# Layer-normed causal attention plus fp8-rounded linear layer with residual

A Trainium2 kernel in raw Bass, and a series of changes to it. Each change is traced through the code, then its result is given.

The kernel walks eight batches in steps numbered -1 to 9, and each engine's queue runs its own step function over neighbouring batches. PE computes the score products, the value products into `pso`, the projections and the transposes, with banks `A` and `B` shared in a fixed order through `take`. ACT evacuates PSUM and takes the exponentials into `probs`, Pool applies the causal mask, splits q and k and rounds the linear layer's input, and DVE does the maxima, the clipping, the normalisation and the final sums. The DMA queue gathers the bf16 parts of q and k into `q_stack` and `k_stack` and stores the output. Counting semaphores, most of them raised a fixed number of times per batch, order reads and writes between and within queues.

## The inputs

The reference program's inputs, by name, type and shape:

~~~text
L0_attn_x: float32 [8, 256, 256]
L0_attn_Wqkv: float32 [256, 768]
L0_attn_bqkv: float32 [768]
L0_attn_Wo: float32 [256, 256]
L0_attn_bo: float32 [256]
L0_ffn_weight: float8_e4m3fn [256, 256]
L0_ffn_weight_scale: float32 []
L0_ffn_input_scale: bfloat16 []
~~~

## The kernel

This version passes the check below. Parts that the changes do not touch are left out, as marked.

~~~python
from contextlib import ExitStack
import concourse.bass as bass
from concourse import mybir
ALU = mybir.AluOpType
ACT = mybir.ActivationFunctionType
AX_X = mybir.AxisListType.X
BF16 = mybir.dt.bfloat16
FP16 = mybir.dt.float16
F32 = mybir.dt.float32
I32 = mybir.dt.int32
U8 = mybir.dt.uint8
U16 = mybir.dt.uint16
P = 128
B = 8
S = 256
D = 256
H = 16
HD = D // H
TB = S // P
KT = D // P
HALF = H // 2
SLOTS = 6
EPS = 1e-5
SCALE = HD ** -0.5
MASKED = -10000.0 / SCALE
FP8_MAX = 448.0
PARTS = 3
Q_ROWS = (0, 0, 1, 0, 1, 2)
K_ROWS = (0, 1, 0, 2, 1, 0)
BLOCKS = len(Q_ROWS)
PROD = HD * BLOCKS
STACKS = 3
FIXED_ROWS = 32
ROW_MAX = PROD
ROW_MASK = PROD + PARTS
MB = 5
MASK_ROWS = -(-P // MB)
K_SOFT = PROD + PARTS
K_MAX = ROW_MASK + MASK_ROWS
G = 2.0 ** 24
MASK_C = 16.0
NVC = HD + 1
USES = {
# ... lines 44 to 46 left out
EARLY = B - 2
USES_BEFORE = {"A": [("k", 0), ("k", 1)], "B": [("xT", 0), ("q", 0), ("xT", 1), ("q", 1), ("v", 0)]}
FIRST, LAST = -1, B + 1
class Step:
    def __init__(self, n):
        self.n, self.like, self.par = n, n, n % 2
    def has(self, off):
        return 0 <= self.like + off < B
    def uses(self, bank):
        uses = [(who, off) for who, off in USES[bank]
                if self.has(off) and (who, self.like + off) not in USES_BEFORE[bank]]
        if bank == "A" and self.like == EARLY + 1:
            uses.remove(("max_h1", 0))
        return uses
    def does(self, name):
        return name in [who for bank in "AB" for who, _ in self.uses(bank)]
    def use_before(self, bank, name):
# ... lines 64 to 71 left out
        return USES_BEFORE[bank][-1]
def all_steps(eng, run):
    for n in range(FIRST, LAST + 1):
        run(Step(n))
def wait(eng, sem, value):
    if value > 0:
        eng.wait_ge(sem, value)
def build(nc, x, wqkv, bqkv, wo, bo, w8, w8_scale, in_scale, out):
    ctx = ExitStack()
    with ctx:
        def sb(name, shape, dt=F32):
            return ctx.enter_context(nc.sbuf_tensor(name, shape, dt))
        def psum(name, shape, dt=F32):
            return ctx.enter_context(nc.psum_tensor(name, shape, dt))
        def sem(name):
            return ctx.enter_context(nc.semaphore(name))
# ... lines 88 to 116 left out
        NT = B * TB
# ... lines 118 to 131 left out
        x_exp = sb("x_exp", [P, KT, S])
        x_big = sb("x_big", [P, 2, KT, S])
        x_sum = sb("x_sum", [P, KT, S])
        xq = sb("xq", [P, 2, KT, S], BF16)
        parts = {qk: sb(f"{qk}_parts", [P, 2, PARTS, KT, S], BF16) for qk in "qk"}
        rest = {qk: sb(f"{qk}_rest", [P, KT, S]) for qk in "qk"}
        q_stack = sb("q_stack", [P, STACKS, H, S], BF16)
        k_stack = sb("k_stack", [P, STACKS, H, S], BF16)
        v_sb = sb("v_sb", [P, 2, TB, H, 32])
        row_max = sb("row_max", [P, 2, TB, HALF])
        neg = sb("neg", [P, 2, TB, PARTS, HALF])
        masked_keys = sb("masked_keys", [P, TB])
        row_number = sb("row_number", [P, 1])
        e_arg = sb("e_arg", [P, 2, TB, HALF])
        e_sb = sb("e_sb", [P, 2, TB, H])
        max_rows = sb("max_rows", [PARTS * HALF, 2, S], BF16)
        probs = sb("probs", [P, 2, 1024])
        o_raw = sb("o_raw", [P, 2, 2, S])
        o_masked = sb("o_masked", [P, TB, H, NVC])
        o_sum = sb("o_sum", [P, 2, H, NVC])
        o_den = sb("o_den", [P, 2, H])
        o_tok = sb("o_tok", [P, 2, TB, P])
        oT = sb("oT", [P, 2, KT, S])
        xb = sb("xb", [P, TB, D])
        y1 = sb("y1", [P, 2, TB, D])
        y = sb("y", [P, 2, TB, D])
# ... lines 158 to 160 left out
        bank = {"A": psum("bankA", [P, 512]), "B": psum("bankB", [P, 512])}
        x_landed = [sem(f"x{g}_landed") for g in range(3)]
        w_landed, bqk_landed, ffn_landed = sem("w_landed"), sem("bqk_landed"), sem("ffn_landed")
        wv_landed, proj_landed = sem("wv_landed"), sem("proj_landed")
# ... lines 165 to 169 left out
        v_ones_ready = sem("v_ones_ready")
        bias_mm, bv_T_ready, out_bias_ready = sem("bias_mm"), sem("bv_T_ready"), sem("out_bias_ready")
        std_ready = sem("std_ready")
        dve_chain, w8_mm, w8T_ready = sem("dve_chain"), sem("w8_mm"), sem("w8T_ready")
        w8_ready = sem("w8_ready")
        xn_ready, xT_mm, xT_ready = sem("xn_ready"), sem("xT_mm"), sem("xT_ready")
        q_mm, k_mm, v_mm = sem("q_mm"), sem("k_mm"), sem("v_mm")
        part1_ready, rest_ready = sem("part1_ready"), sem("rest_ready")
        part2_ready, split_ready = sem("part2_ready"), sem("split_ready")
        stack_landed = [sem(f"stack{i}_landed") for i in range(STACKS)]
        v_ready = sem("v_ready")
        ph1_mm, max_done = sem("ph1_mm"), sem("max_done")
        neg_step, max_mm, max_rows_ready = sem("neg_step"), sem("max_mm"), sem("max_rows_ready")
        max_landed = [sem(f"max_landed{h}") for h in range(2)]
        e_ready = sem("e_ready")
        causal_part = sem("causal_part")
        ph2_mm, exp_done, causal_done, pv_mm = sem("ph2_mm"), sem("exp_done"), sem("causal_done"), sem("pv_mm")
        o_raw_ready, o_mm, suffix_mm = sem("o_raw_ready"), sem("o_mm"), sem("suffix_mm")
        masked_ready, norm_step = sem("masked_ready"), sem("norm_step")
        oT_mm, oT_ready = sem("oT_mm"), sem("oT_ready")
        quant_dve, quant_pool = sem("quant_dve"), sem("quant_pool")
        ffn_mm, xb_ready, y1_ready = sem("ffn_mm"), sem("xb_ready"), sem("y1_ready")
        proj_mm, y_ready = sem("proj_mm"), sem("y_ready")
        out_landed = [sem(f"out_landed{p}") for p in range(2)]
        read = {"xT": (xT_ready, 1, 1), "q": (rest_ready, 2, 1), "k": (rest_ready, 2, 2),
                "v": (v_ready, 1, 1), "max_h0": (max_rows_ready, 2, 1), "max_h1": (max_rows_ready, 2, 2),
                "suffix": (masked_ready, 2, 2),
                "o0": (norm_step, 6, 1), "o1": (norm_step, 6, 4),
                "norm_o0": (oT_ready, 2, 1), "norm_o1": (oT_ready, 2, 2),
                "ffn": (y1_ready, 1, 1), "proj": (y_ready, 1, 1)}
        FIXED_DMAS = 2
        BLOCK_DMAS = 2 * BLOCKS
        WARM_UP = 18
        NEG = 4
        CONSTS = 3
        X_GROUPS = ((0, TB), (TB, 2 * TB), (2 * TB, B * TB))
        def stack_full(b):
            turns = b // STACKS
            return 16 * (FIXED_DMAS + BLOCK_DMAS * (turns + 1) + turns)
        def split(eng, b, par, qk):
            j = "qk".index(qk)
            pt, r = parts[qk], rest[qk]
            wait(eng, rest_ready, 2 * b + j + 1)
            eng.tensor_scalar(pt[:, par, 1], r[:], 1.0, 1.0, ALU.mult, ALU.mult).then_inc(part2_ready, 1)
            wait(eng, part2_ready, 2 * b + j + 1)
            eng.tensor_tensor(pt[:, par, 2], r[:], pt[:, par, 1], ALU.subtract).then_inc(split_ready, 1)
        def upper(words):
            return words.bitcast(BF16)[..., 1::2]
        def neg_cols(half, t):
            return upper(neg[:, half, t].rearrange("p r h -> p (r h)"))
        x_tok = x.rearrange("b (t p) d -> p (b t) d", p=P)
        block = ctx.enter_context(nc.Block())
        @block.sync
        def _(sp):
            def load_x(g):
                lo, hi = X_GROUPS[g]
                sp.dma_start(x_all[:, lo:hi, :], x_tok[:, lo:hi, :]).then_inc(x_landed[g], 16)
            def fixed_in_stack(i):
                for dst, rows in ((k_stack, fixed_k), (q_stack, fixed_q)):
                    sp.dma_start(dst[ROW_MAX:ROW_MAX + FIXED_ROWS, i],
                                 rows[:].rearrange("r t p -> r (t p)").unsqueeze(1).to_broadcast([FIXED_ROWS, H, S])
                                 ).then_inc(stack_landed[i], 16)
            for par in range(2):
# ... lines 233 to 251 left out
            def blocks(b, qk, part):
                stack = (q_stack, k_stack)["qk".index(qk)]
                for i, held in enumerate((Q_ROWS, K_ROWS)["qk".index(qk)]):
                    if held == part:
                        sp.dma_start(stack[i:PROD:BLOCKS, b % STACKS].rearrange("d (h o) t -> d h (o t)", o=2),
                                     parts[qk][:, b % 2, part].rearrange("p o t -> p (o t)")
                                     ).then_inc(stack_landed[b % STACKS], 16)
            def to_stack(b):
                if b >= STACKS:
                    sp.wait_ge(ph2_mm, SLOTS * (b - STACKS + 1))
                    sp.dma_start(q_stack[ROW_MAX:ROW_MASK, b % STACKS],
                                 fixed_q[0:PARTS].rearrange("r t p -> r (t p)").unsqueeze(1).to_broadcast([PARTS, H, S])
# ... lines 264 to 267 left out
                for j, qk in enumerate("qk"):
                    sp.wait_ge(part2_ready, 2 * b + j + 1)
                    blocks(b, qk, 1)
                    sp.wait_ge(split_ready, 2 * b + j + 1)
                    blocks(b, qk, 2)
            def max_to_stack(b, par, half):
                wait(sp, max_rows_ready, 2 * b + half + 1)
                sp.dma_start(q_stack[ROW_MAX:ROW_MASK, b % STACKS, HALF * half:HALF * half + HALF, :],
                             max_rows[:, half, :]).then_inc(max_landed[half], 16)
            def run(st):
                n, p = st.n, st.par
                if st.like == EARLY + 1:
                    max_to_stack(n, p, 1)
                if st.has(-2):
                    wait(sp, y_ready, n - 1)
                    sp.dma_start(out[n - 2].rearrange("(t p) d -> p t d", p=P),
                                 y[:, p]).then_inc(out_landed[p], 16)
                if st.does("max_h1"):
                    max_to_stack(n, p, 1)
                if st.does("xT"):
                    to_stack(n + 2)
                if st.has(1):
                    max_to_stack(n + 1, 1 - p, 0)
# ... lines 291 to 299 left out
        def _(pool):
            steps = [0]
            def link(ins):
                steps[0] += 1
                ins.then_inc(pool_chain, 1)
                pool.wait_ge(pool_chain, steps[0])
            pool.memset(ident[:], 0.0)
# ... lines 307 to 316 left out
            for j in range(MB):
# ... lines 318 to 322 left out
                if j < MB - 1:
                    link(ins)
            ins.then_inc(const_ready, 1)
            pool.affine_select(out=later[:], in_=later[:], compare_op=ALU.is_gt, fill=0.0,
                               base=0, pattern=[[-1, P]], channel_multiplier=1).then_inc(const_ready, 1)
            link(pool.memset(neg_floor[:], -MASKED))
            pool.affine_select(out=neg_floor[:, TB - 1], in_=neg_floor[:, TB - 1], compare_op=ALU.not_equal,
                               fill=3.0e38, base=-(P - 1), pattern=[[0, HALF]],
                               channel_multiplier=1).then_inc(floor_ready, 1)
            pool.memset(v_sb[:], 1.0).then_inc(v_ones_ready, 1)
            pool.wait_ge(floor_ready, 1)
            pool.wait_ge(v_ones_ready, 1)
            def causal(b, i):
                c = SLOTS * b + i
                wait(pool, exp_done, c + 1)
                pr = probs[:, i % 2, :]
                if i % 3 < 2:
                    v, heads = pr.rearrange("p (h t) -> p h t", h=4)[:, :, 0:P], 4
                else:
                    v, heads = pr.rearrange("p (h t) -> p h t", h=HALF), HALF
                for lo in range(0, heads, 2):
                    ins = pool.affine_select(out=v[:, lo:lo + 2], in_=v[:, lo:lo + 2], compare_op=ALU.is_ge, fill=0.0,
                                             base=0, pattern=[[0, 2], [1, P]], channel_multiplier=-1)
                    if lo + 2 < heads:
                        ins.then_inc(causal_part, 1)
                ins.then_inc(causal_done, 1)
            def round_x(b, par):
                wait(pool, quant_dve, 4 * b + 4)
                pool.tensor_tensor(x_sum[:], x_clip[:, par], x_big[:, par], ALU.add).then_inc(quant_pool, 1)
                wait(pool, quant_pool, 2 * b + 1)
                wait(pool, ffn_mm, b - 1)
                pool.tensor_tensor(xq[:, par], x_sum[:], x_big[:, par], ALU.subtract).then_inc(quant_pool, 1)
            def residual(b):
                wait(pool, y1_ready, b)
                pool.tensor_tensor(xb[:], x_all[:, TB * b:TB * b + TB, :],
                                   out_bias[:].unsqueeze(1).to_broadcast([P, TB, D]),
                                   ALU.add).then_inc(xb_ready, 1)
            def run(st):
                n, p = st.n, st.par
                if st.has(0):
                    causal(n, 0)
                    causal(n, 1)
                    if st.like == 0:
                        round_x(0, 0)
                        pool.wait_ge(out_bias_ready, 1)
                        for g in range(3):
                            pool.wait_ge(x_landed[g], 16)
                        residual(0)
                    causal(n, 2)
                if st.does("xT"):
                    split(pool, n + 2, p, "q")
                    split(pool, n + 2, p, "k")
                if st.has(0):
                    causal(n, 3)
                if st.has(1) and st.like > FIRST:
                    round_x(n + 1, 1 - p)
                if st.has(0):
                    causal(n, 4)
                if st.has(1) and st.like > FIRST:
                    residual(n + 1)
                if st.has(0):
                    causal(n, 5)
            pool.wait_ge(split_ready, 2)
            for qk in "qk":
                split(pool, 1, 1, qk)
            all_steps(pool, run)
        @block.scalar
        def _(act):
            def square_roots(g):
                lo, hi = X_GROUPS[g]
                act.wait_ge(init_dve, 2 * g + 1)
                act.activation(std[:, lo:hi], var_eps[:, lo:hi], ACT.Sqrt).then_inc(std_ready, 1)
            def exponentials(st, b, i):
                c = SLOTS * b + i
                act.wait_ge(ph2_mm, c + 1)
                wait(act, pv_mm, c - 1)
                ps = ps1 if st.like == B - 1 and i % 2 else ps2
                act.activation(probs[:, i % 2, :], ps[:], ACT.Exp, scale=SCALE).then_inc(exp_done, 1)
            def part1(b, par, qk, bk):
                j = "qk".index(qk)
                act.wait_ge((q_mm, k_mm)[j], b + 1)
                if b >= 2:
                    act.wait_ge(stack_landed[(b - 2) % STACKS], stack_full(b - 2))
                for half in range(2):
                    ins = act.activation(parts[qk][:, par, 0, half, :], bank[bk][:, half * S:half * S + S],
                                         ACT.Identity, bias=bqk_col[:, 2 * half + j:2 * half + j + 1])
                ins.then_inc(part1_ready, 1)
            def values_out(b, par):
                act.wait_ge(v_mm, b + 1)
                wait(act, pv_mm, SLOTS * (b - 1))
                wait(act, suffix_mm, b - 1)
                act.activation(v_sb[:, par, :, :, 0:HD], bank["B"][:].rearrange("p (t h d) -> p t h d", t=TB, h=H),
                               ACT.Copy).then_inc(v_ready, 1)
            def o_out(b, half):
                c = 2 * b + half
                act.wait_ge(pv_mm, SLOTS * b + 3 * half + 3)
                wait(act, o_mm, c - 1)
                act.activation(o_raw[:, half], pso[:, half], ACT.Copy).then_inc(o_raw_ready, 1)
            def oT_out(st, b, half, bk):
                c = 2 * b + half
                act.wait_ge(oT_mm, c + 1)
                wait(act, proj_mm, b - 1)
                src = (ps1[:, 512:512 + S], ps2[:, 0:S])[half] if st.like == B else bank[bk][:, 0:S]
                act.activation(oT[:, 1 - st.par, half], src, ACT.Copy).then_inc(oT_ready, 1)
            def max_out(b, par, half, bk):
# ... lines 428 to 430 left out
                act.activation(e_sb[:, par, :, HALF * half:HALF * half + HALF], e_arg[:, half], ACT.Exp,
                               scale=SCALE).then_inc(e_ready, 1)
                act.wait_ge(max_mm, c + 1)
                wait(act, max_landed[half], 16 * b)
# ... lines 435 to 437 left out
            def xT_out(b, par):
                act.wait_ge(xT_mm, b + 1)
                wait(act, v_mm, b - 1)
                wait(act, quant_dve, 4 * (b - 2) + 1)
                act.activation(xT[:, par], bank["B"][:].rearrange("p (k s) -> p k s", k=KT), ACT.Copy).then_inc(xT_ready, 1)
            def run(st):
                n, p = st.n, st.par
                if st.has(0):
                    exponentials(st, n, 0)
                if st.has(-1):
                    o_out(n - 1, 1)
                    oT_out(st, n - 1, 0, "A")
                if st.does("xT"):
                    xT_out(n + 2, p)
                if st.has(0):
                    exponentials(st, n, 1)
                if st.does("max_h1"):
                    max_out(n, p, 1, "A")
                if st.does("xT"):
                    part1(n + 2, p, "q", "B")
                if st.has(0):
                    exponentials(st, n, 2)
                if st.does("xT"):
                    part1(n + 2, p, "k", "A")
                if st.has(0):
                    exponentials(st, n, 3)
                    o_out(n, 0)
                if st.does("v"):
                    values_out(n + 1, 1 - p)
                if st.has(0):
                    exponentials(st, n, 4)
                if st.like == B - 1:
                    exponentials(st, n, 5)
                if st.has(-1):
                    oT_out(st, n - 1, 1, "A")
                if st.has(1):
                    max_out(n + 1, 1 - p, 0, "B")
                if st.has(0) and st.has(1):
                    exponentials(st, n, 5)
                if st.like == EARLY:
                    max_out(n + 1, 1 - p, 1, None)
            square_roots(0)
            act.wait_ge(w_landed, 16)
            for k in range(KT):
                for o in range(2):
                    ins = act.activation(wqk_sb[:, k].rearrange("p (j o d h) -> p j o d h", j=2, o=2, d=HD)[:, :, o],
                                         wqkv_sb[:, k, 0:2 * D].rearrange("p (j h o d) -> p j o d h", j=2, o=2, d=HD)[:, :, o],
                                         ACT.Copy)
            ins.then_inc(w_ordered, 1)
            for b in range(2):
                xT_out(b, b)
# ... lines 489 to 498 left out
        def _(dve):
            steps = [0]
            def link(ins, s=dve_chain):
                steps[0] += 1
                ins.then_inc(s, 1)
                dve.wait_ge(s, steps[0])
            def moments(lo, hi):
                for t in range(lo, hi):
                    ins = dve.bn_stats(stats[:, t, :], x_all[:, t, :])
                return ins
            def variances(g):
                lo, hi = X_GROUPS[g]
                for t in range(lo, hi):
                    ins = dve.bn_aggr(mean_var[:, t, :], stats[:, t, :])
                link(ins)
                dve.tensor_scalar(var_eps[:, lo:hi], mean_var[:, lo:hi, 1], EPS, None, ALU.add).then_inc(init_dve, 1)
            def inverse_std(g):
                lo, hi = X_GROUPS[g]
# ... lines 517 to 523 left out
            def normalise(b, par):
                wait(dve, xT_mm, b - 1)
                for t in range(TB):
                    i = TB * b + t
                    ins = dve.tensor_scalar(xn[:, par, t, :], x_all[:, i, :],
                                            mean_var[:, i, 0:1], rstd[:, i:i + 1],
                                            ALU.subtract, ALU.mult)
                ins.then_inc(xn_ready, 1)
            def scales():
                dve.wait_ge(ffn_landed, 3 * 16)
                link(dve.tensor_copy(in_scale_f[:], in_scale_bf[:]))
                dve.tensor_tensor(ffn_scale[:], in_scale_f[:], w8_scale_f[:], ALU.mult)
                link(dve.reciprocal(inv_in_scale[:], in_scale_f[:]))
            def fp8_weight_fields():
                link(dve.tensor_copy(w8_wide[:], w8_raw[:]))
                dve.tensor_scalar(w8_mag[:], w8_wide[:], 0x7F, 7, ALU.bitwise_and, ALU.logical_shift_left)
                link(dve.tensor_scalar(w8_sign[:], w8_wide[:], 0x80, 8, ALU.bitwise_and, ALU.logical_shift_left))
            def fp8_weight():
                link(dve.tensor_tensor(w8_bits[:], w8_mag[:], w8_sign[:], ALU.bitwise_or))
                dve.tensor_scalar(w8_bf[:], w8_bits[:].bitcast(FP16), 256.0, None, ALU.mult).then_inc(w8_ready, 1)
            def clip_x(b, par):
                dve.wait_ge(xT_ready, b + 1)
                dve.tensor_scalar(x_over[:], xT[:, par], inv_in_scale[:, 0:1], FP8_MAX,
                                  ALU.mult, ALU.min).then_inc(quant_dve, 1)
                dve.wait_ge(quant_dve, 4 * b + 1)
                wait(dve, quant_pool, 2 * (b - 1))
                dve.tensor_scalar(x_clip[:, par], x_over[:], -FP8_MAX, None, ALU.max).then_inc(quant_dve, 1)
                dve.wait_ge(quant_dve, 4 * b + 2)
                dve.tensor_scalar(x_exp[:].bitcast(I32), x_clip[:, par].bitcast(I32), 0x7F800000, None,
                                  ALU.bitwise_and).then_inc(quant_dve, 1)
                dve.wait_ge(quant_dve, 4 * b + 3)
                dve.tensor_scalar(x_big[:, par], x_exp[:], 2.0 ** -6, 1.5 * 2.0 ** 20, ALU.max, ALU.mult).then_inc(quant_dve, 1)
            def maxima(st, b, i):
                half, j = i // 3, i % 3
                dve.wait_ge(ph1_mm, SLOTS * b + i + 1)
                ps = ps2 if st.like == FIRST and i % 2 else ps1
                if j == 0:
                    src, dst = ps[:].rearrange("p (h s) -> p h s", h=HALF), row_max[:, half, 0, :]
                else:
                    src, dst = ps[:].rearrange("p (h s) -> p h s", h=4), row_max[:, half, 1, 4 * j - 4:4 * j]
                dve.tensor_reduce(dst, src, AX_X, ALU.max).then_inc(max_done, 1)
            def negate_and_split(b, half):
                c = 2 * b + half
                at = NEG * c
                dve.wait_ge(max_done, SLOTS * b + 3 * half + 3)
                wait(dve, e_ready, c - 1)
                wait(dve, max_mm, c - 1)
# ... lines 571 to 573 left out
                dve.tensor_tensor(neg[:, half, :, 1, :], neg[:, half, :, 0, :], upper(neg[:, half, :, 0, :]),
                                  ALU.subtract).then_inc(neg_step, 1)
                dve.tensor_scalar(e_arg[:, half], neg[:, half, :, 0, :], MASKED, 0.0, ALU.add, ALU.min).then_inc(neg_step, 1)
                dve.wait_ge(neg_step, at + 2)
                dve.tensor_tensor(neg[:, half, :, 2, :], neg[:, half, :, 1, :], upper(neg[:, half, :, 1, :]),
                                  ALU.subtract).then_inc(neg_step, 1)
            def rest1(b, par, qk, bk):
                j = "qk".index(qk)
                dve.wait_ge(part1_ready, 2 * b + j + 1)
                wait(dve, split_ready, 2 * (b - 1) + j + 1)
                for half in range(2):
                    ins = dve.scalar_tensor_tensor(out=rest[qk][:, half, :], in0=bank[bk][:, half * S:half * S + S],
                                                   scalar=bqk_col[:, 2 * half + j:2 * half + j + 1],
                                                   in1=parts[qk][:, par, 0, half, :], op0=ALU.add, op1=ALU.subtract)
                ins.then_inc(rest_ready, 1)
            def masked_part(b, par):
                dve.wait_ge(e_ready, 2 * b + 2)
# ... lines 591 to 598 left out
            def sum_o(st, b, half, bk):
                c = 2 * b + half
                dve.wait_ge(o_mm, c + 1)
                dve.wait_ge(masked_ready, 2 * b + 2)
                src = ps1[:, 0:512] if st.like == B else bank[bk][:]
                dve.tensor_tensor(o_sum[:, half].rearrange("p (t h) d -> p t h d", t=TB),
                                  src.rearrange("p (t h d) -> p t h d", t=TB, h=HALF)[:, :, :, 0:NVC],
                                  o_masked[:, :, HALF * half:HALF * half + HALF, :], ALU.add).then_inc(norm_step, 1)
            def divide_o(b, half):
                c = 2 * b + half
# ... lines 609 to 615 left out
            def add_up(st, b, par):
                dve.wait_ge(proj_mm, b + 1)
                wait(dve, out_landed[par], 8 * (b - par) + 16)
                src = pso[:, 0] if st.like == B + 1 else bank["A"][:].rearrange("p (t d) -> p t d", t=TB)
                dve.tensor_tensor(y[:, par], src, y1[:, par], ALU.add).then_inc(y_ready, 1)
            def run(st):
                n, p = st.n, st.par
                if st.does("xT") and st.like > 0:
                    normalise(n + 2, p)
                if st.has(-2) and st.like != B:
                    add_up(st, n - 2, p)
                if st.has(1):
                    maxima(st, n + 1, 0)
                if st.does("max_h1"):
                    negate_and_split(n, 1)
                if st.like == 0:
                    dve.wait_ge(w8_mm, 1)
                    dve.tensor_copy(w8T[:], pso[:, 0, 1].bitcast(BF16).rearrange("p (k o) -> p k o", k=KT)).then_inc(w8T_ready, 1)
                    dve.wait_ge(bias_mm, 2)
                    dve.wait_ge(proj_landed, 2 * 16)
                    dve.tensor_tensor(out_bias[:], pso[:, 1, 0], bo_all[:], ALU.add).then_inc(out_bias_ready, 1)
                    clip_x(0, 0)
                if st.has(1):
                    maxima(st, n + 1, 1)
                if st.has(1) and FIRST < st.like < EARLY:
                    clip_x(n + 1, 1 - p)
                if st.does("xT"):
                    rest1(n + 2, p, "q", "B")
                if st.has(1):
                    maxima(st, n + 1, 2)
                if st.like == EARLY:
                    clip_x(n + 1, 1 - p)
                if st.does("xT"):
                    rest1(n + 2, p, "k", "A")
                if st.has(1):
                    negate_and_split(n + 1, 0)
                if st.has(-1):
                    sum_o(st, n - 1, 1, "A")
                if st.has(1):
                    maxima(st, n + 1, 3)
                if st.has(-1):
                    divide_o(n - 1, 1)
                if st.like == B:
                    add_up(st, n - 2, p)
                if st.has(0):
                    dve.wait_ge(ffn_mm, n + 1)
                    dve.wait_ge(xb_ready, n + 1)
                    dve.scalar_tensor_tensor(out=y1[:, p], in0=bank["A"][:].rearrange("p (t d) -> p t d", t=TB),
                                             scalar=ffn_scale[:, 0:1], in1=xb[:], op0=ALU.mult, op1=ALU.add).then_inc(y1_ready, 1)
                if st.has(1):
                    maxima(st, n + 1, 4)
                if st.has(0):
                    masked_part(n, p)
                if st.has(1):
                    maxima(st, n + 1, 5)
                if st.like == FIRST:
                    inverse_std(2)
                    normalise(2, 0)
                if st.like == EARLY:
                    negate_and_split(n + 1, 1)
                if st.has(0):
                    sum_o(st, n, 0, "B")
                    divide_o(n, 0)
            for g in range(2):
                dve.wait_ge(x_landed[g], 16)
                link(moments(*X_GROUPS[g]))
                variances(g)
# ... lines 683 to 697 left out
            split(dve, 0, 0, "k")
            dve.wait_ge(x_landed[2], 16)
            moments(at, at + 5)
            rest1(1, 1, "q", "B")
# ... lines 702 to 716 left out
        def _(pe):
            def take(st, bk, name):
                if st is None:
                    before = taken[bk][-1] if taken[bk] else None
                    taken[bk].append((name, sum(who == name for who, _ in taken[bk])))
                else:
                    before = st.use_before(bk, name)
                if before:
                    who, b = before
                    s, per_batch, count = read[who]
                    pe.wait_ge(s, per_batch * b + count)
                return bank[bk]
# ... lines 729 to 753 left out
            def phase2(st, b, par, i):
                half, j = i // 3, i % 3
                if st.like == B - 1:
                    ps = (ps2, ps1)[i % 2]
                    pe.wait_ge(max_done, SLOTS * B)
                    if i == 1:
                        pe.wait_ge(max_rows_ready, 2 * B)
                    pe.wait_ge(exp_done, SLOTS * b + max(i - 1, 0))
                else:
                    ps = ps2
                    wait(pe, exp_done, SLOTS * b + i)
                if j == 0:
                    pe.wait_ge(max_landed[half], 16 * (b + 1))
                if j < 2:
                    for h in range(4):
                        hh = HALF * half + 4 * j + h
                        mm = pe.matmul(ps[:, h * S:h * S + S], k_stack[0:K_SOFT, b % STACKS, hh, 0:P],
                                       q_stack[0:K_SOFT, b % STACKS, hh, :], start=True, stop=True)
                else:
                    for h in range(HALF):
                        hh = HALF * half + h
                        mm = pe.matmul(ps[:, h * P:h * P + P], k_stack[0:K_SOFT, b % STACKS, hh, P:S],
                                       q_stack[0:K_SOFT, b % STACKS, hh, P:S], start=True, stop=True)
                mm.then_inc(ph2_mm, 1)
            def values(st, b, par, i):
                half, j = i // 3, i % 3
                pe.wait_ge(causal_part, 2 * 5 * b + 5 * half + (1, 2, 5)[j])
                pe.wait_ge(causal_done, SLOTS * b + i + 1)
                if j == 0:
                    wait(pe, o_raw_ready, 2 * (b - 1) + half + 1)
                    if half == 0:
                        pe.wait_ge(v_ready, b + 1)
                    if st.like == 0:
                        pe.wait_ge(w8T_ready, 1)
                        pe.wait_ge(out_bias_ready, 1)
                pr = probs[:, i % 2, :]
                if j < 2:
                    for q in range(4):
                        mm = pe.matmul(pso[32 * q:32 * q + 32, half, j, :], v_sb[:, par, 0, HALF * half + 4 * j + q, :],
                                       pr[:, q * S:q * S + S], start=(j == 0), stop=False, skip_group_check=True)
                else:
                    for g in range(2):
                        for q in range(4):
                            h = 4 * g + q
                            mm = pe.matmul(pso[32 * q:32 * q + 32, half, g, P:S], v_sb[:, par, 1, HALF * half + h, :],
                                           pr[:, h * P:h * P + P], start=False, stop=True, skip_group_check=True)
                mm.then_inc(pv_mm, 1)
            def transpose_x(st, b, par):
                pe.wait_ge(xn_ready, b + 1)
                dst = take(st, "B", "xT")
                for k in range(KT):
                    for t in range(TB):
                        mm = pe.transpose(dst[:, k * S + t * P:k * S + t * P + P], xn[:, par, t, k * P:k * P + P], ident[:])
                mm.then_inc(xT_mm, 1)
            def project_qk(st, b, par, qk, bk):
                j = "qk".index(qk)
                pe.wait_ge(xT_ready, b + 1)
                dst = take(st, bk, qk)
                for m in range(KT):
                    for k in range(KT):
                        col = j * D + m * P
                        mm = pe.matmul(dst[:, m * S:m * S + S], wqk_sb[:, k, col:col + P], xT[:, par, k, :],
                                       start=(k == 0), stop=(k == KT - 1))
                mm.then_inc((q_mm, k_mm)[j], 1)
            def tokens_by(dst, lhsT, rhs):
                for t in range(TB):
                    for k in range(KT):
                        mm = pe.matmul(dst[:, t * D:t * D + D], lhsT[:, k, t * P:t * P + P], rhs[:, k, :],
                                       start=(k == 0), stop=(k == KT - 1))
                return mm
            def project_v(st, b, par):
                pe.wait_ge(xT_ready, b + 1)
                tokens_by(take(st, "B", "v"), xT[:, par], wqkv_sb[:, :, 2 * D:]).then_inc(v_mm, 1)
            def transpose_max(st, b, half, bk):
                pe.wait_ge(neg_step, NEG * (2 * b + half) + NEG)
                dst = take(st, bk, f"max_h{half}").ap().bitcast(BF16)
                for t in range(TB):
                    mm = pe.transpose(dst[0:PARTS * HALF, t * P:t * P + P],
                                      neg_cols(half, t), ident_bf[:])
                mm.then_inc(max_mm, 1)
            def suffix(st, b, par):
                pe.wait_ge(v_ready, b + 1)
                dst = take(st, "B", "suffix")
                w = H * HD
                pe.matmul(dst[:, 0:w], later[:], v_sb[:, par, 0, :, 0:HD], start=True, stop=False)
                pe.matmul(dst[:, 0:w], ones[:], v_sb[:, par, 1, :, 0:HD], start=False, stop=True)
                pe.matmul(dst[:, w:2 * w], later[:], v_sb[:, par, 1, :, 0:HD], start=True, stop=True).then_inc(suffix_mm, 1)
            def transpose_o(st, b, half, bk):
                pe.wait_ge(o_raw_ready, 2 * b + half + 1)
                dst = ps1[:, 0:512] if st.like == B else take(st, bk, f"o{half}")
                for t in range(TB):
                    for g in range(2):
                        at = (2 * t + g) * P
                        mm = pe.transpose(dst[:, at:at + P], o_raw[:, half, g, t * P:t * P + P], ident[:])
                mm.then_inc(o_mm, 1)
            def transpose_norm_o(st, b, half):
                pe.wait_ge(norm_step, 3 * (2 * b + half) + 3)
                dst = (ps1[:, 512:1024], ps2[:, 0:512])[half] if st.like == B else take(st, "A", f"norm_o{half}")
                for t in range(TB):
                    mm = pe.transpose(dst[:, t * P:t * P + P], o_tok[:, half, t, :], ident[:])
                mm.then_inc(oT_mm, 1)
# ... lines 855 to 867 left out
            def transpose_max_early(b):
                pe.wait_ge(neg_step, NEG * (2 * b + 1) + NEG)
                dst = ps1[:].bitcast(BF16)
                for t in range(TB):
                    mm = pe.transpose(dst[0:PARTS * HALF, t * P:t * P + P],
                                      neg_cols(1, t), ident_bf[:])
                mm.then_inc(max_mm, 1)
            def bias_product():
                pe.wait_ge(bv_T_ready, 1)
                pe.wait_ge(proj_landed, 2 * 16)
                for k in range(KT):
                    mm = pe.matmul(pso[:, 1, 0], bv_T[:, k], wo_sb[:, k], start=(k == 0), stop=(k == KT - 1))
                mm.then_inc(bias_mm, 1)
# ... lines 881 to 915 left out
            def run(st):
                n, p = st.n, st.par
                if st.like == B:
                    last_step(st)
                for i in range(SLOTS if st.like < B else 0):
                    if st.has(1):
                        phase1(st, n + 1, 1 - p, i)
                        if st.like == FIRST and i == 1:
                            bias_product()
                        if i == (4 if st.like == FIRST else 5):
                            transpose_max(st, n + 1, 0, "B")
                    if st.has(0) and st.like < B - 1:
                        phase2(st, n, p, i)
                    elif st.has(0):
                        for j in ((0, 1) if i == 0 else (i + 1,) if i + 1 < SLOTS else ()):
                            phase2(st, n, p, j)
                    if i > 0 and st.has(0):
                        values(st, n, p, i - 1)
                    if i == 0 and st.has(-1):
                        values(st, n - 1, 1 - p, SLOTS - 1)
                    if i == 0:
                        if st.has(-1):
                            transpose_norm_o(st, n - 1, 0)
                        if st.does("xT"):
                            transpose_x(st, n + 2, p)
                    elif i == 1:
                        if st.does("max_h1"):
                            transpose_max(st, n, 1, "A")
                        if st.does("xT"):
                            project_qk(st, n + 2, p, "q", "B")
                    elif i == 2:
                        if st.does("xT"):
                            project_qk(st, n + 2, p, "k", "A")
                    elif i == 3:
                        if st.has(-1):
                            transpose_o(st, n - 1, 1, "A")
                        if st.does("v"):
                            project_v(st, n + 1, 1 - p)
                        if st.has(0):
                            pe.wait_ge(quant_pool, 2 * n + 2)
                            tokens_by(take(st, "A", "ffn"), xq[:, p], w8T[:]).then_inc(ffn_mm, 1)
                    elif i == 4:
                        if st.has(0):
                            suffix(st, n, p)
                        if st.has(-1):
                            transpose_norm_o(st, n - 1, 1)
                    else:
                        if st.has(0):
                            transpose_o(st, n, 0, "B")
                        if st.has(-1) and st.has(1):
                            project_o(st, n - 1, 0)
                            if st.like == EARLY:
                                transpose_max_early(n + 1)
                            project_o(st, n - 1, 1)
            all_steps(pe, run)
_INS = ["L0_attn_x", "L0_attn_Wqkv", "L0_attn_bqkv", "L0_attn_Wo", "L0_attn_bo", "L0_ffn_weight",
        "L0_ffn_weight_scale", "L0_ffn_input_scale"]
def kernel(**inputs):
# ... lines 974 to 979 left out
    for name in _INS:
        a = _np.ascontiguousarray(inputs[name])
        arrays[f"in_{name}_dram"] = a
        args.append(nc.dram_tensor(f"in_{name}_dram", a.shape, _mybir.dt.from_np(a.dtype), kind="ExternalInput").ap())
    args.append(nc.dram_tensor("out_0_dram", (B, S, D), _mybir.dt.float32, kind="ExternalOutput").ap())
# ... lines 985 to 988 left out
~~~

## The check

Each version is built for the chip and then run in the instruction-level simulator with its race detector on. The run must end, and the outputs must be finite and agree with the reference within bounds. A version can fail by a data race (a PSUM bank conflict among them), a semaphore race, a deadlock, NaN or inf, wrong values, a read of memory that it has not written, or a refusal by the build. The simulator fills memory that was never written with NaN and refuses most reads of bytes that still belong to an earlier tile.

## Change 1, to the kernel above

~~~diff
--- before.py
+++ after.py
@@ -145,7 +145,7 @@
         e_arg = sb("e_arg", [P, 2, TB, HALF])
         e_sb = sb("e_sb", [P, 2, TB, H])
         max_rows = sb("max_rows", [PARTS * HALF, 2, S], BF16)
-        probs = sb("probs", [P, 2, 1024])
+        probs = sb("probs", [P, SLOTS, 1024])
         o_raw = sb("o_raw", [P, 2, 2, S])
         o_masked = sb("o_masked", [P, TB, H, NVC])
         o_sum = sb("o_sum", [P, 2, H, NVC])
@@ -212,7 +212,9 @@
             wait(eng, rest_ready, 2 * b + j + 1)
             eng.tensor_scalar(pt[:, par, 1], r[:], 1.0, 1.0, ALU.mult, ALU.mult).then_inc(part2_ready, 1)
             wait(eng, part2_ready, 2 * b + j + 1)
-            eng.tensor_tensor(pt[:, par, 2], r[:], pt[:, par, 1], ALU.subtract).then_inc(split_ready, 1)
+            for k in range(KT):
+                ins = eng.tensor_tensor(pt[:, par, 2, k], r[:, k], pt[:, par, 1, k], ALU.subtract)
+            ins.then_inc(split_ready, 1)
         def upper(words):
             return words.bitcast(BF16)[..., 1::2]
         def neg_cols(half, t):
@@ -395,9 +397,9 @@
             def exponentials(st, b, i):
                 c = SLOTS * b + i
                 act.wait_ge(ph2_mm, c + 1)
-                wait(act, pv_mm, c - 1)
+                wait(act, pv_mm, c - SLOTS + 1)
                 ps = ps1 if st.like == B - 1 and i % 2 else ps2
-                act.activation(probs[:, i % 2, :], ps[:], ACT.Exp, scale=SCALE).then_inc(exp_done, 1)
+                act.activation(probs[:, i, :], ps[:], ACT.Exp, scale=SCALE).then_inc(exp_done, 1)
             def part1(b, par, qk, bk):
                 j = "qk".index(qk)
                 act.wait_ge((q_mm, k_mm)[j], b + 1)
@@ -461,10 +463,10 @@
                     part1(n + 2, p, "k", "A")
                 if st.has(0):
                     exponentials(st, n, 3)
-                    o_out(n, 0)
                 if st.does("v"):
                     values_out(n + 1, 1 - p)
                 if st.has(0):
+                    o_out(n, 0)
                     exponentials(st, n, 4)
                 if st.like == B - 1:
                     exponentials(st, n, 5)
@@ -548,6 +550,7 @@
                 dve.wait_ge(quant_dve, 4 * b + 1)
                 wait(dve, quant_pool, 2 * (b - 1))
                 dve.tensor_scalar(x_clip[:, par], x_over[:], -FP8_MAX, None, ALU.max).then_inc(quant_dve, 1)
+            def magnitude_x(b, par):
                 dve.wait_ge(quant_dve, 4 * b + 2)
                 dve.tensor_scalar(x_exp[:].bitcast(I32), x_clip[:, par].bitcast(I32), 0x7F800000, None,
                                   ALU.bitwise_and).then_inc(quant_dve, 1)
@@ -635,6 +638,7 @@
                     dve.wait_ge(proj_landed, 2 * 16)
                     dve.tensor_tensor(out_bias[:], pso[:, 1, 0], bo_all[:], ALU.add).then_inc(out_bias_ready, 1)
                     clip_x(0, 0)
+                    magnitude_x(0, 0)
                 if st.has(1):
                     maxima(st, n + 1, 1)
                 if st.has(1) and FIRST < st.like < EARLY:
@@ -645,6 +649,8 @@
                     maxima(st, n + 1, 2)
                 if st.like == EARLY:
                     clip_x(n + 1, 1 - p)
+                if st.has(1) and FIRST < st.like:
+                    magnitude_x(n + 1, 1 - p)
                 if st.does("xT"):
                     rest1(n + 2, p, "k", "A")
                 if st.has(1):
@@ -786,7 +792,7 @@
                     if st.like == 0:
                         pe.wait_ge(w8T_ready, 1)
                         pe.wait_ge(out_bias_ready, 1)
-                pr = probs[:, i % 2, :]
+                pr = probs[:, i, :]
                 if j < 2:
                     for q in range(4):
                         mm = pe.matmul(pso[32 * q:32 * q + 32, half, j, :], v_sb[:, par, 0, HALF * half + 4 * j + q, :],
@@ -929,10 +935,11 @@
                     elif st.has(0):
                         for j in ((0, 1) if i == 0 else (i + 1,) if i + 1 < SLOTS else ()):
                             phase2(st, n, p, j)
-                    if i > 0 and st.has(0):
+                    if i > 0 and st.like == B - 1:
                         values(st, n, p, i - 1)
                     if i == 0 and st.has(-1):
-                        values(st, n - 1, 1 - p, SLOTS - 1)
+                        for j in range(SLOTS // 2, SLOTS):
+                            values(st, n - 1, 1 - p, j)
                     if i == 0:
                         if st.has(-1):
                             transpose_norm_o(st, n - 1, 0)
@@ -947,10 +954,13 @@
                         if st.does("xT"):
                             project_qk(st, n + 2, p, "k", "A")
                     elif i == 3:
+                        if st.does("v"):
+                            project_v(st, n + 1, 1 - p)
                         if st.has(-1):
                             transpose_o(st, n - 1, 1, "A")
-                        if st.does("v"):
-                            project_v(st, n + 1, 1 - p)
+                        if st.has(0) and st.like < B - 1:
+                            for j in range(SLOTS // 2):
+                                values(st, n, p, j)
                         if st.has(0):
                             pe.wait_ge(quant_pool, 2 * n + 2)
                             tokens_by(take(st, "A", "ffn"), xq[:, p], w8T[:]).then_inc(ffn_mm, 1)
~~~

The change gives `probs` six slots, runs `values` in groups of three, moves `project_v` and `values_out` earlier, separates `magnitude_x` from `clip_x`, and cuts the subtraction in `split` by `k`. Two things are to be checked: whether `exponentials`, `causal` and `values` address the same slot of `probs` for every `i`, and whether the reordered waits on `pv_mm`, `v_mm` and `o_raw_ready` form no cycle.

`exponentials` writes `probs[:, i, :]` and `values` reads `probs[:, i, :]`. The diff leaves `causal` at `pr = probs[:, i % 2, :]`, so `causal(0, 2)` works in slot 0. Its first instruction covers two heads of 128, columns 0 to 255. PE's `values` for slot 0 of batch 0 reads those columns after `causal_part` 1 and `causal_done` 1, which are the two increments of `causal(0, 0)`. It now runs at `i == 3`, behind `phase2` of slot 3, which awaits `exp_done` 3, the very count that releases `causal(0, 2)`. Pool's write and PE's read of slot 0 are therefore unordered, on a chip as well.

Slots 2 to 5 are also never masked, but that would show only in the outputs, after the run; the race stops it in step 0.

At the second place no circle closes. `values_out` awaits `project_v`, which PE issues before `values(n, 0)` and which needs no exponential past slot 2. `o_out(n, 0)` awaits `pv_mm` 6n + 3 from those calls, and their `o_raw_ready` 2n - 1 comes from the step before.

Verdict: it fails with a data race.

Result: the version failed with a data race.

~~~text
RaceCondition: Single-core race (core 0)
READ(probs) without proper synchronization with prior op WRITE(probs) which is Pool instruction #42, but this READ is only synchronized with Pool instructions through #36.
Prior Instruction I-372 :  PL TensorScalarAffineSelect wait:S[exp_done]>=3 out=[dt.float32@probs_set:[[6144, 128], [1, 256]]] in=[R[Pool_zero], dt.float32@probs_set:[[6144, 128], [1, 256]]] base=0 pattern=[[0, 2], [1, 128]] channel_multiplier=-1 compare_op=AluOpType.is_ge fill_value=nan  update:S[causal_part]++1
Current Instruction I-2053 :  PE Matmult wait:S[out_bias_ready]>=1 out=[dt.float32@pso_set:[[1024, 32], [1, 256]]] in=[dt.float32@probs_set:[[6144, 128], [1, 256]], dt.float32@v_sb_set:[[2048, 128], [1, 32]]] start_tensor_calc=True stop_tensor_calc=False tile_size=(128, 32) tile_position=(0, 0) 
~~~

## Change 2, to the kernel above

~~~diff
--- before.py
+++ after.py
@@ -145,7 +145,7 @@
         e_arg = sb("e_arg", [P, 2, TB, HALF])
         e_sb = sb("e_sb", [P, 2, TB, H])
         max_rows = sb("max_rows", [PARTS * HALF, 2, S], BF16)
-        probs = sb("probs", [P, 2, 1024])
+        probs = sb("probs", [P, SLOTS, 1024])
         o_raw = sb("o_raw", [P, 2, 2, S])
         o_masked = sb("o_masked", [P, TB, H, NVC])
         o_sum = sb("o_sum", [P, 2, H, NVC])
@@ -335,7 +335,7 @@
             def causal(b, i):
                 c = SLOTS * b + i
                 wait(pool, exp_done, c + 1)
-                pr = probs[:, i % 2, :]
+                pr = probs[:, i, :]
                 if i % 3 < 2:
                     v, heads = pr.rearrange("p (h t) -> p h t", h=4)[:, :, 0:P], 4
                 else:
@@ -348,15 +348,19 @@
                 ins.then_inc(causal_done, 1)
             def round_x(b, par):
                 wait(pool, quant_dve, 4 * b + 4)
-                pool.tensor_tensor(x_sum[:], x_clip[:, par], x_big[:, par], ALU.add).then_inc(quant_pool, 1)
+                for k in range(KT):
+                    ins = pool.tensor_tensor(x_sum[:, k], x_clip[:, par, k], x_big[:, par, k], ALU.add)
+                ins.then_inc(quant_pool, 1)
                 wait(pool, quant_pool, 2 * b + 1)
                 wait(pool, ffn_mm, b - 1)
-                pool.tensor_tensor(xq[:, par], x_sum[:], x_big[:, par], ALU.subtract).then_inc(quant_pool, 1)
+                for k in range(KT):
+                    ins = pool.tensor_tensor(xq[:, par, k], x_sum[:, k], x_big[:, par, k], ALU.subtract)
+                ins.then_inc(quant_pool, 1)
             def residual(b):
                 wait(pool, y1_ready, b)
-                pool.tensor_tensor(xb[:], x_all[:, TB * b:TB * b + TB, :],
-                                   out_bias[:].unsqueeze(1).to_broadcast([P, TB, D]),
-                                   ALU.add).then_inc(xb_ready, 1)
+                for t in range(TB):
+                    ins = pool.tensor_tensor(xb[:, t], x_all[:, TB * b + t, :], out_bias[:], ALU.add)
+                ins.then_inc(xb_ready, 1)
             def run(st):
                 n, p = st.n, st.par
                 if st.has(0):
@@ -395,9 +399,9 @@
             def exponentials(st, b, i):
                 c = SLOTS * b + i
                 act.wait_ge(ph2_mm, c + 1)
-                wait(act, pv_mm, c - 1)
+                wait(act, pv_mm, c - SLOTS + 1)
                 ps = ps1 if st.like == B - 1 and i % 2 else ps2
-                act.activation(probs[:, i % 2, :], ps[:], ACT.Exp, scale=SCALE).then_inc(exp_done, 1)
+                act.activation(probs[:, i, :], ps[:], ACT.Exp, scale=SCALE).then_inc(exp_done, 1)
             def part1(b, par, qk, bk):
                 j = "qk".index(qk)
                 act.wait_ge((q_mm, k_mm)[j], b + 1)
@@ -461,10 +465,10 @@
                     part1(n + 2, p, "k", "A")
                 if st.has(0):
                     exponentials(st, n, 3)
-                    o_out(n, 0)
                 if st.does("v"):
                     values_out(n + 1, 1 - p)
                 if st.has(0):
+                    o_out(n, 0)
                     exponentials(st, n, 4)
                 if st.like == B - 1:
                     exponentials(st, n, 5)
@@ -548,6 +552,7 @@
                 dve.wait_ge(quant_dve, 4 * b + 1)
                 wait(dve, quant_pool, 2 * (b - 1))
                 dve.tensor_scalar(x_clip[:, par], x_over[:], -FP8_MAX, None, ALU.max).then_inc(quant_dve, 1)
+            def magnitude_x(b, par):
                 dve.wait_ge(quant_dve, 4 * b + 2)
                 dve.tensor_scalar(x_exp[:].bitcast(I32), x_clip[:, par].bitcast(I32), 0x7F800000, None,
                                   ALU.bitwise_and).then_inc(quant_dve, 1)
@@ -635,6 +640,7 @@
                     dve.wait_ge(proj_landed, 2 * 16)
                     dve.tensor_tensor(out_bias[:], pso[:, 1, 0], bo_all[:], ALU.add).then_inc(out_bias_ready, 1)
                     clip_x(0, 0)
+                    magnitude_x(0, 0)
                 if st.has(1):
                     maxima(st, n + 1, 1)
                 if st.has(1) and FIRST < st.like < EARLY:
@@ -645,6 +651,8 @@
                     maxima(st, n + 1, 2)
                 if st.like == EARLY:
                     clip_x(n + 1, 1 - p)
+                if st.has(1) and FIRST < st.like:
+                    magnitude_x(n + 1, 1 - p)
                 if st.does("xT"):
                     rest1(n + 2, p, "k", "A")
                 if st.has(1):
@@ -786,7 +794,7 @@
                     if st.like == 0:
                         pe.wait_ge(w8T_ready, 1)
                         pe.wait_ge(out_bias_ready, 1)
-                pr = probs[:, i % 2, :]
+                pr = probs[:, i, :]
                 if j < 2:
                     for q in range(4):
                         mm = pe.matmul(pso[32 * q:32 * q + 32, half, j, :], v_sb[:, par, 0, HALF * half + 4 * j + q, :],
@@ -929,10 +937,11 @@
                     elif st.has(0):
                         for j in ((0, 1) if i == 0 else (i + 1,) if i + 1 < SLOTS else ()):
                             phase2(st, n, p, j)
-                    if i > 0 and st.has(0):
+                    if i > 0 and st.like == B - 1:
                         values(st, n, p, i - 1)
                     if i == 0 and st.has(-1):
-                        values(st, n - 1, 1 - p, SLOTS - 1)
+                        for j in range(SLOTS // 2, SLOTS):
+                            values(st, n - 1, 1 - p, j)
                     if i == 0:
                         if st.has(-1):
                             transpose_norm_o(st, n - 1, 0)
@@ -947,10 +956,13 @@
                         if st.does("xT"):
                             project_qk(st, n + 2, p, "k", "A")
                     elif i == 3:
+                        if st.does("v"):
+                            project_v(st, n + 1, 1 - p)
                         if st.has(-1):
                             transpose_o(st, n - 1, 1, "A")
-                        if st.does("v"):
-                            project_v(st, n + 1, 1 - p)
+                        if st.has(0) and st.like < B - 1:
+                            for j in range(SLOTS // 2):
+                                values(st, n, p, j)
                         if st.has(0):
                             pe.wait_ge(quant_pool, 2 * n + 2)
                             tokens_by(take(st, "A", "ffn"), xq[:, p], w8T[:]).then_inc(ffn_mm, 1)
~~~

The change gives `probs` six slots, groups `values` in threes, moves `project_v` and `values_out` earlier, separates `magnitude_x`, and slices the instructions of `round_x` and `residual`. Two things are to be checked: whether the last slice's increment of `quant_pool` or `xb_ready` covers the earlier slice, and whether the wait on `pv_mm` in `exponentials` protects each `probs` slot without a cycle.

Each pair of slices in `round_x` and `residual` spans all 128 partitions, and only the second increments, so `quant_pool` still counts two per batch and `xb_ready` one. The Trainium skill's GPSIMD page has each Q7 core finish its 16 partitions of one instruction before it starts the next, and an instruction completes when all eight cores are done. The second slice's increment thus covers the first for the waits `2 * b + 1`, `2 * n + 2` and `n + 1`. `magnitude_x` follows each `clip_x` before the next, keeping `quant_dve` at four per batch.

With c = 6b + i, `exponentials` awaits `pv_mm` c - 5. `values` keeps ascending order, so that increment belongs to batch b - 1, slot i, the slot's last reader; `causal` masks the same slot.

In step n, slots 3 to 5 of batch n - 1 are read behind `phase2(n, 0)`, which needs no exponential past `exp_done` 6n. `project_v` stands ahead of `values(n, 0)` and releases `values_out`. `o_out(n, 0)` then needs 6n + 3, which rests on exponentials of slots 0 to 2, already issued. No circle closes.

Verdict: it passes the check.

Result: the version passed the check.

## Change 3, on top of change 2

~~~diff
--- before.py
+++ after.py
@@ -212,7 +212,9 @@
             wait(eng, rest_ready, 2 * b + j + 1)
             eng.tensor_scalar(pt[:, par, 1], r[:], 1.0, 1.0, ALU.mult, ALU.mult).then_inc(part2_ready, 1)
             wait(eng, part2_ready, 2 * b + j + 1)
-            eng.tensor_tensor(pt[:, par, 2], r[:], pt[:, par, 1], ALU.subtract).then_inc(split_ready, 1)
+            for k in range(KT):
+                ins = eng.tensor_tensor(pt[:, par, 2, k], r[:, k], pt[:, par, 1, k], ALU.subtract)
+            ins.then_inc(split_ready, 1)
         def upper(words):
             return words.bitcast(BF16)[..., 1::2]
         def neg_cols(half, t):
~~~

The change replaces the single subtraction in `split` with one instruction per `k`, of which only the last increments `split_ready`. Two things are to be checked: whether that increment, on either engine that runs `split`, covers the first slice of part 2 of `parts` before `blocks` reads it, and whether both reads of `rest` are finished before `rest1` overwrites it.

KT is 2, so the loop writes `pt[:, par, 2, 0]` and then `pt[:, par, 2, 1]`, together the same 512 columns, and `split_ready` still rises once per batch and per q or k. Pool and DVE both run `split`. On Pool each Q7 core finishes its partitions of the first slice before it begins the second. For DVE, the Trainium skill's PSUM page names the queue strict FIFO, and both slices stream through its one pipeline in turn. The increment of the second slice thus covers the first, and `to_stack` awaits `2 * b + j + 1` before `blocks(b, qk, 2)` reads part 2.

`rest[qk]` is read by the `tensor_scalar` that writes part 1 and by the two subtractions. The engine awaits `part2_ready` 2b + j + 1 before the first subtraction, so the first read, and the part 1 that the slices use, are complete. `rest1` for the next batch awaits `split_ready` 2b + j + 1, raised by the second subtraction, so each read is over before the buffer is overwritten.

Verdict: it passes the check.

Result: the version passed the check.
